# A change to a kernel

A Trainium2 kernel in raw Bass. Each change is traced through the code before it is run; then its result is given, and at the end why.

## The inputs

From the reference program:

~~~python
kernel_name = 'mk_dlrm_tower_d1_rec_r8_1bdcd7'
~~~

The reference program's inputs, by name, type and shape:

~~~text
dense_ctx: float32 [1024, 16]
ids: int32 [1024, 39]
tbl_0: float32 [1250, 16]
tbl_1: float32 [1250, 16]
tbl_2: float32 [12500, 16]
tbl_3: float32 [1000, 16]
tbl_4: float32 [12500, 16]
tbl_5: float32 [1000, 16]
tbl_6: float32 [1000, 16]
tbl_7: float32 [1250, 16]
tbl_8: float32 [1000, 16]
tbl_9: float32 [12500, 16]
tbl_10: float32 [1250, 16]
tbl_11: float32 [1250, 16]
tbl_12: float32 [1000, 16]
tbl_13: float32 [12500, 16]
tbl_14: float32 [1000, 16]
tbl_15: float32 [1000, 16]
tbl_16: float32 [12500, 16]
tbl_17: float32 [1250, 16]
tbl_18: float32 [1000, 16]
tbl_19: float32 [1250, 16]
tbl_20: float32 [12500, 16]
tbl_21: float32 [125000, 16]
tbl_22: float32 [1000, 16]
tbl_23: float32 [12500, 16]
tbl_24: float32 [12500, 16]
tbl_25: float32 [1250, 16]
tbl_26: float32 [12500, 16]
tbl_27: float32 [1250, 16]
tbl_28: float32 [12500, 16]
tbl_29: float32 [125000, 16]
tbl_30: float32 [125000, 16]
tbl_31: float32 [12500, 16]
tbl_32: float32 [125000, 16]
tbl_33: float32 [125000, 16]
tbl_34: float32 [1250, 16]
tbl_35: float32 [12500, 16]
tbl_36: float32 [125000, 16]
tbl_37: float32 [125000, 16]
tbl_38: float32 [12500, 16]
W_top1: float32 [272, 512]
b_top1: float32 [512]
W_top2: float32 [512, 256]
b_top2: float32 [256]
W_top3: float32 [256, 1]
L0_rec_w0: float32 [39, 39, 128]
L0_rec_w1: float32 [39, 64, 128]
L0_rec_w2: float32 [39, 64, 128]
L0_rec_b0: float32 [128]
L0_rec_b1: float32 [128]
L0_rec_b2: float32 [128]
~~~

## The kernel

This version passes the check below. Parts that the changes do not touch are left out, as marked.

~~~python
import concourse.bass as bass
from concourse import mybir
from contextlib import ExitStack
BATCH, FIELDS, DIM = 1024, 39, 16
LAYER = 128
NEXT = LAYER // 2
BLOCK = 64
BLOCKS = BATCH // BLOCK
COLS = BLOCK * DIM
BANK = 512
PAIRS = (FIELDS + 1) // 2
SHIFTS = FIELDS // 2 + 1
PER = 3
T0 = -(-SHIFTS // PER)
T1 = -(-FIELDS * NEXT // 128)
ROWS0 = PER * FIELDS
LAST0 = (SHIFTS - PER * (T0 - 1)) * FIELDS
REPEATS = 5
SROWS = REPEATS * FIELDS
STEP = 2 * T1 + T0
REST = T1 - T0
SHIFT = [11 * t % FIELDS for t in range(T1)]
TWIN = T1 - 1
assert sorted((SHIFT[t] + 25 * half) % FIELDS for t in range(T1) for half in range(2)) == sorted([0] + [*range(FIELDS)])
TOP1, TOP2 = 512, 256
TILES1, TILES2 = TOP1 // 128, TOP2 // 128
HALVES = BATCH // BANK
AT_ONCE = 128 // DIM
GROUPS = -(-PAIRS // AT_ONCE)
KINDS = ["GFDGDFF", "GFDGF" * 2 + "GFHGF" + "GFDGF", "GGDGF" + "GFDGF" + "GFHGF" + "GFDGF"]
SHORT = 12
TILES = [list(range(T0)),
         list(range(T0)) + list(range(T0, T0 + 5)) + [TWIN] + list(range(T0 + 5, TWIN)),
         list(range(T0, T1)) + list(range(T0))]
assert all(ts[SHORT] == TWIN for ts in TILES[1:])
assert all(k.count("H") == 1 and k[SHORT] == "H" for k in KINDS[1:])
SPLITS = [[t for t, k in enumerate(ks) if k != "F"] for ks in KINDS]
FULLS = [[t for t, k in enumerate(ks) if k == "F"] for ks in KINDS]
SPLIT_AT = [0, len(SPLITS[0]), len(SPLITS[0]) + len(SPLITS[1])]
FULL_AT = [0, len(FULLS[0]), len(FULLS[0]) + len(FULLS[1])]
N_SPLIT = sum(map(len, SPLITS))
N_FULL = sum(map(len, FULLS))
PRODS, PARTS = 6, 4
ORDER = [(1, t) for t in range(T1)] + [(0, t) for t in range(T0)] + [(2, t) for t in range(T1)]
L1, L0, L2 = 0, T1, T1 + T0
KIND = [KINDS[l][t] for l, t in ORDER]
def rows(l, t):
    if l == 0:
        return ROWS0 if t < T0 - 1 else LAST0
    return 128
def field_at(l, t, p):
    shift = SHIFT[TILES[l][t]]
    if l and TILES[l][t] == TWIN:
        p = p % NEXT
    return (p + shift) % FIELDS
def tile_slot(parity, tile):
    return parity * T0 + tile if tile < T0 else T0 + tile
PROLOGUE = -1
LAST = BLOCKS - 1
def is_step(n, m):
    return isinstance(n, int) and n == m
def executed(n):
    js = range(L0, L2) if is_step(n, PROLOGUE) else range(STEP)
    return [j for j in js if not (is_step(n, LAST) and L0 <= j < L2)]
def reached(n, j, kinds):
    of_step = sum(k in kinds for k in KIND)
    if is_step(n, PROLOGUE):
        return sum(KIND[i] in kinds for i in range(L0, j + 1))
    prologue = sum(k in kinds for k in KINDS[0])
    if j < 0:
        return n * of_step + prologue - sum(k in kinds for k in KIND[STEP + j + 1:])
    return n * of_step + prologue + sum(KIND[i] in kinds for i in executed(n) if i <= j)
def earlier(n, j):
    return [i for i in reversed(executed(n)) if i < j] + list(range(-1, -STEP - 1, -1))
def product_slot(j):
    return j % PRODS
def product_before(n, j):
    return next(i for i in earlier(n, j) if product_slot(i % STEP) == product_slot(j))
def part_slot(j):
    return sum(k != "F" for k in KIND[:j]) % PARTS
def parts_before(n, j):
    return next(i for i in earlier(n, j) if KIND[i] != "F" and part_slot(i % STEP) == part_slot(j))
def build(nc, ids, base, table, w0, w0t, w1, w2, b0, b1, b2, dense, wt1, bt1, wt2, bt2, wt3, out):
    f32, f32r, i32 = mybir.dt.float32, mybir.dt.float32r, mybir.dt.int32
    ALU = mybir.AluOpType
    ACT = mybir.ActivationFunctionType
    AX = mybir.AxisListType
    x0_rows = nc.dram_tensor("x0_rows", [BLOCKS, SROWS, COLS], f32, kind="Internal").ap()
    with ExitStack() as ctx:
        def sb(name, shape, dt=f32):
            return ctx.enter_context(nc.sbuf_tensor(name, shape, dt))
        def ps(name):
            return ctx.enter_context(nc.psum_tensor(name, [128, COLS], f32))
        def sem(name):
            return ctx.enter_context(nc.semaphore(name))
        rows_idx = sb("rows_idx", [128, BLOCKS * PAIRS], i32)
        base_sb = sb("base_sb", [128, BLOCKS * PAIRS], i32)
        block_idx = [sb(f"block_idx{p}", [128, PAIRS], i32) for p in range(2)]
        emb = [sb(f"emb{p}", [128, PAIRS * DIM]) for p in range(2)]
        ident = sb("ident", [128, 128])
        x0T = sb("x0T", [128, GROUPS, 128])
        stack_at = nc.sbuf_base
        x0_stack = sb("x0_stack", [128, COLS])
        SLOTS = 2 * T0 + REST
        x0_tiles = sb("x0_tiles", [128, SLOTS, COLS])
        prod_at = nc.sbuf_base
        prod = sb("prod", [128, PRODS, COLS])
        lo = nc.alloc_sbuf_tensor_at("lo", [128, PRODS, COLS], f32r, offset=prod_at)
        hi = sb("hi", [128, PARTS, COLS], f32r)
        direct01 = sb("direct01", [128, COLS])
        direct2 = sb("direct2", [128, COLS])
        logit01 = sb("logit01", [128, BLOCK + BATCH])
        logit2 = sb("logit2", [128, BLOCK + BATCH])
        wfull = sb("wfull", [128, N_FULL, LAYER])
        whi = sb("whi", [128, N_SPLIT, LAYER], f32r)
        wlo = sb("wlo", [128, N_SPLIT, LAYER], f32r)
        bias = sb("bias", [LAYER, 3])
        wt3_sb = sb("wt3_sb", [128, TOP2 // 128])
        bt1_sb = sb("bt1_sb", [128, TOP1 // 128])
        bt2_sb = sb("bt2_sb", [128, TOP2 // 128])
        acc = [ps("acc0"), ps("acc1")]
        xk = [ps("xk0"), ps("xk1")]
        STAGED = -(-(N_SPLIT + len(FULLS[0]) + T0) * LAYER // COLS)
        stage = x0_tiles[:, SLOTS - STAGED:SLOTS, :].rearrange("p t c -> p (t c)").rearrange("p (w s) -> p w s", s=LAYER)
        w_stage = stage[:, 0:N_SPLIT, :]
        w0f_stage = stage[:, N_SPLIT:N_SPLIT + len(FULLS[0]), :]
        w0t_stage = stage[:, N_SPLIT + len(FULLS[0]):N_SPLIT + len(FULLS[0]) + T0, :]
        pairs_r = nc.alloc_sbuf_tensor_at("pairs_r", [128, 1 + SLOTS, COLS], f32r, offset=stack_at)
        tiles_r = pairs_r[:, 1:, :]
        wt1_sb = x0_tiles[:, 0, :].rearrange("p (t n) -> p t n", n=TOP1)
        wt2_sb = x0_tiles[:, 1, :].rearrange("p (t n) -> p t n", n=TOP2)
        dense_sb = x0_tiles[0:DIM, 2, 0:BATCH]
        wt1d_sb = x0_tiles[0:DIM, 3, 0:TOP1]
        wt1_hi, wt1_lo = (pairs_r[:, p, :].rearrange("p (t n) -> p t n", n=TOP1) for p in (5, 6))
        wt2_hi, wt2_lo = (pairs_r[:, p, :].rearrange("p (t n) -> p t n", n=TOP2) for p in (7, 0))
        own = tile_slot(LAST % 2, 0)
# ... lines 137 to 153 left out
        tile_loaded = [sem(f"tile_loaded{q}") for q in range(SLOTS)]
        w0_loaded = sem("w0_loaded")
        w0_cleared = sem("w0_cleared")
        w0_summed = sem("w0_summed")
        w12_loaded = sem("w12_loaded")
        whi_ready = sem("whi_ready")
        wlo_ready = sem("wlo_ready")
        top_loaded = sem("top_loaded")
        bias_loaded = sem("bias_loaded")
        product_ready = sem("product_ready")
        hi_ready = sem("hi_ready")
        lo_ready_d = sem("lo_ready_d")
        lo_ready_g = sem("lo_ready_g")
        tile_used = sem("tile_used")
        xk_ready = [sem(f"xk{p}_ready") for p in range(2)]
        z_evacuated = [sem(f"z{l}_evacuated") for l in range(3)]
        direct2_cleared = sem("direct2_cleared")
        direct01_summed = sem("direct01_summed")
        direct2_summed = sem("direct2_summed")
        top_rounded = sem("top_rounded")
# ... lines 174 to 185 left out
        def each_step(eng, step):
            with eng.Fori(0, BLOCKS // 2 - 1) as g:
                step(2 * g, 0)
                step(2 * g + 1, 1)
            step(LAST - 1, 0)
            step(LAST, 1)
        def top_bank(layer, c, m):
            bank = lambda z, i: z[:, i * BANK:(i + 1) * BANK]
            free, busy = accumulator(0, LAST % 2), accumulator(1, LAST % 2)
            if layer == 3:
                return bank(busy, c)
            places = ((free, xk[0]), (busy, xk[1])) if layer == 1 else ((free,), (xk[0],))
            return bank(places[c][m // 2], m % 2)
        def past_end(n, ahead):
            return isinstance(n, int) and n + ahead > LAST
        def accumulator(l, parity):
            return acc[1 - parity if l == 0 else parity]
        @block.sync
        def _(sp):
            def load_weights():
                n = len(SPLITS[0])
                sp.dma_start(w_stage[0:ROWS0, 0:n, :], w0[:, 0:n, :]).then_inc(w0_loaded, 16)
                sp.dma_start(w0f_stage[0:ROWS0, 0:len(FULLS[0]) - 1, :], w0[:, n:T0 - 1, :]).then_inc(w0_loaded, 16)
                sp.dma_start(w0f_stage[0:LAST0, len(FULLS[0]) - 1, :], w0[0:LAST0, T0 - 1, :]).then_inc(w0_loaded, 16)
# ... lines 210 to 222 left out
            def load_top():
                sp.dma_start(wt1_sb[0:NEXT, 0, :], wt1[NEXT:2 * NEXT, :]).then_inc(top_loaded, 16)
                sp.dma_start(wt1_sb[NEXT:128, 0, :], wt1[0:NEXT, :]).then_inc(top_loaded, 16)
                sp.dma_start(wt1_sb[:, 1, :], wt1[128:256, :]).then_inc(top_loaded, 16)
                sp.dma_start(wt1d_sb, wt1[256:256 + DIM, :]).then_inc(top_loaded, 16)
                sp.dma_start(wt2_sb, wt2.rearrange("(t p) n -> p t n", p=128)).then_inc(top_loaded, 16)
                sp.dma_start(wt3_sb[:, :], wt3).then_inc(top_loaded, 16)
                sp.dma_start(bt1_sb[:, :], bt1).then_inc(top_loaded, 16)
                sp.dma_start(bt2_sb[:, :], bt2).then_inc(top_loaded, 16)
                sp.dma_start(dense_sb, dense).then_inc(top_loaded, 16)
            def rows_ap(m, row, dims):
                return bass.AP(x0_rows.tensor, (m * SROWS + row) * COLS, dims)
            def write_rows(m):
                sp.wait_ge(rows_copied, m + 1)
                sp.nop(nofuse=True)
                for g in range(GROUPS):
                    first = g * AT_ONCE
                    for half in range(2):
                        fields = min(AT_ONCE, (PAIRS, FIELDS - PAIRS)[half] - first)
                        sp.dma_start(rows_ap(m, half * PAIRS + first, [[BLOCK, fields * DIM], [1, BLOCK]]),
                                     x0T[0:fields * DIM, g, half * BLOCK:(half + 1) * BLOCK]
                                     ).then_inc(rows_written, 16)
            def repeat_rows(m):
                sp.wait_ge(rows_written, 6 * 16 * (m + 1))
                sp.nop(nofuse=True)
                sp.dma_start(rows_ap(m, FIELDS, [[COLS, FIELDS], [FIELDS * COLS, REPEATS - 1], [1, COLS]]),
                             rows_ap(m, 0, [[COLS, FIELDS], [0, REPEATS - 1], [1, COLS]])
                             ).then_inc(rows_repeated, 16)
            def load_stack(m):
                sp.wait_ge(rows_repeated, 16 * (m + 1))
                sp.nop(nofuse=True)
                for g in range(PER):
                    sp.dma_start(x0_stack[g * FIELDS:(g + 1) * FIELDS, :], rows_ap(m, g, [[COLS, FIELDS], [1, COLS]])
                                 ).then_inc(stack_loaded, 16)
            def load_tile(m, parity, tile):
                slot = tile_slot(parity, tile)
                if tile == TWIN:
                    for half in range(2):
                        sp.dma_start(x0_tiles[half * NEXT:(half + 1) * NEXT, slot, :],
                                     rows_ap(m, SHIFT[tile], [[COLS, NEXT], [1, COLS]])
                                     ).then_inc(tile_loaded[slot], 16)
                else:
                    sp.dma_start(x0_tiles[:, slot, :], rows_ap(m, SHIFT[tile], [[COLS, 128], [1, COLS]])
                                 ).then_inc(tile_loaded[slot], 16)
            sp.dma_start(rows_idx[:, :], ids).then_inc(ids_loaded, 16)
            sp.dma_start(base_sb[:, :], base).then_inc(ids_loaded, 16)
            load_weights()
            write_rows(0)
            repeat_rows(0)
            load_stack(0)
            for tile in range(T1):
                if tile_slot(0, tile) == SLOTS - STAGED:
                    sp.wait_ge(wlo_ready, 3)
                load_tile(0, 0, tile)
            write_rows(1)
            repeat_rows(1)
            sp.wait_ge(product_ready, T0)
            load_stack(1)
            for tile in range(T0):
                load_tile(1, 1, tile)
            def step(n, parity):
                if not past_end(n, 2):
                    write_rows(n + 2)
                if not past_end(n, 1):
                    for t in range(REST):
                        sp.wait_ge(product_ready, reached(n, L2 + t, "FDGH"))
                        sp.nop(nofuse=True)
                        load_tile(n + 1, 1 - parity, TILES[2][t])
                        if t == 0 and not past_end(n, 2):
                            repeat_rows(n + 2)
                            load_stack(n + 2)
                if not past_end(n, 2):
                    for t in range(REST, T1):
                        sp.wait_ge(product_ready, reached(n, L2 + t, "FDGH"))
                        sp.nop(nofuse=True)
                        load_tile(n + 2, parity, TILES[2][t])
                elif not past_end(n, 1):
                    sp.wait_ge(product_ready, reached(n, STEP - 1, "FDGH"))
                    load_top()
            each_step(sp, step)
            sp.wait_ge(y_ready, 2)
            sp.dma_start(out.rearrange("b o -> o b"), y_sb).then_inc(y_stored, 16)
            sp.wait_ge(y_stored, 16)
        @block.gpsimd
        def _(pool):
            def take_indices(m, parity, reuse=True):
                if reuse:
                    pool.wait_ge(rows_gathered[parity], 8 * PAIRS * (m - parity))
                pool.nop(nofuse=True)
                nc.gpsimd.tensor_copy(block_idx[parity][:, :], rows_idx[:, bass.ds(m * PAIRS, PAIRS)]
                                      ).then_inc(idx_ready, 1)
                pool.wait_ge(idx_ready, m + 1)
                if reuse:
                    pool.wait_ge(rows_transposed, m - 1)
                pool.nop(nofuse=True)
            def gather(parity, start, stop):
                for i in range(start, stop):
                    pool.indirect_dma_start(
                        out=emb[parity][:, i * DIM:(i + 1) * DIM], out_offset=None, in_=table,
                        in_offset=bass.IndirectOffsetOnAxis(ap=block_idx[parity][:, i:i + 1], axis=0),
                    ).then_inc(rows_gathered[parity], 16)
            def subtract(n, j):
                r = rows(*ORDER[j])
                pool.wait_ge(hi_ready, reached(n, j, "DGH"))
                nc.gpsimd.tensor_tensor(lo[0:r, product_slot(j), :], prod[0:r, product_slot(j), :],
                                        hi[0:r, part_slot(j), :].bitcast(f32), ALU.subtract).then_inc(lo_ready_g, 1)
            nc.gpsimd.memset(ident[:, :], 0.0).then_inc(ident_zero, 1)
            pool.wait_ge(ids_loaded, 32)
            nc.gpsimd.tensor_tensor(rows_idx[:, :], rows_idx[:, :], base_sb[:, :], ALU.add).then_inc(idx_added, 1)
            pool.wait_ge(idx_added, 1)
            take_indices(0, 0, reuse=False)
            gather(0, 0, PAIRS)
            pool.wait_ge(ident_zero, 1)
            nc.gpsimd.affine_select(out=ident[:, :], in_=ident[:, :], compare_op=ALU.not_equal, fill=1.0, base=0,
                                    pattern=[[-1, 128]], channel_multiplier=1).then_inc(ident_ready, 1)
            take_indices(1, 1, reuse=False)
            gather(1, 0, 14)
            def split_top():
                for i, (w, w_hi, w_lo) in enumerate(((wt1_sb, wt1_hi, wt1_lo), (wt2_sb, wt2_hi, wt2_lo))):
                    pool.wait_ge(top_rounded, i + 1)
                    nc.gpsimd.tensor_tensor(w_lo, w, w_hi.bitcast(f32), ALU.subtract).then_inc(top_split, 1)
            def split_logits():
                for i, logit in enumerate((logit01, logit2)):
                    pool.wait_ge(logits_rounded, i + 1)
                    nc.gpsimd.tensor_tensor(logits_r[0][:, i, BANK:], logit[:, BLOCK:BLOCK + BANK],
                                            logits_r[0][:, i, 0:BANK].bitcast(f32), ALU.subtract
                                            ).then_inc(logits_split[0], 1)
            def split_top1(first, last):
                for m in range(first, last):
                    pool.wait_ge(top1_rounded, m + 1)
                    nc.gpsimd.tensor_tensor(top1_lo[0][:, m, :], top1[0][:, m, :], top1_hi[0][:, m, :].bitcast(f32),
                                            ALU.subtract).then_inc(top1_split[0], 1)
            def layer(n, l, m=None, parity=0, gathers=(0, 0)):
                at, tiles = (L0, L1, L2)[l], [t for t, k in enumerate(KINDS[l]) if k == "G"]
                start, stop = gathers
                if past_end(n, 1):
                    after = {} if l == 1 else {3: split_top, 8: split_logits, 15: lambda: split_top1(0, 1),
                                               18: lambda: split_top1(1, TILES1)}
                else:
                    after = {}
                between = max(1, len(tiles) - (2 if l == 1 else 0))
                for i, t in enumerate(tiles):
                    subtract(n, at + t)
                    if t in after:
                        after[t]()
                    if m is not None and i < between:
                        gather(parity, start + i * (stop - start) // between,
                               start + (i + 1) * (stop - start) // between)
            GATHERS = {0: (0, 4), 2: (4, 12), 1: (12, PAIRS)}
# ... lines 372 to 375 left out
            def step(n, parity):
                m = None if past_end(n, 3) else n + 3
                if m is not None:
                    take_indices(m, 1 - parity)
                if not past_end(n, 1):
                    layer(n, 0, m, 1 - parity, GATHERS[0])
                layer(n, 2, m, 1 - parity, GATHERS[2])
                if not past_end(n, 1):
                    layer(n + 1, 1, m, 1 - parity, GATHERS[1])
# ... lines 385 to 390 left out
        def _(act):
            def copy_rows(m, source, reuse=True):
                act.wait_ge(rows_transposed, m + 1)
                if reuse:
                    act.wait_ge(rows_written, 6 * 16 * m)
                whole, rest = GROUPS - 1, (PAIRS - (GROUPS - 1) * AT_ONCE) * DIM
                nc.scalar.activation(x0T[:, 0:whole, :], source[:, 0:whole * 128], ACT.Copy)
                nc.scalar.activation(x0T[0:rest, whole, :], source[0:rest, whole * 128:GROUPS * 128],
                                     ACT.Copy).then_inc(rows_copied, 1)
            def relu(dst, src, l, first, last):
                return nc.scalar.activation(dst, src, ACT.Relu, bias=bias[first:last, l:l + 1])
            def evacuate(l, m, z, done, copied=None, reuse=True):
                if copied is not None:
                    act.wait_ge(rows_copied, copied)
                act.wait_ge(tile_used, done)
                if l == 0:
                    relu(xk[0][0:NEXT, :], z[0:NEXT, :], 0, 0, NEXT)
                    relu(xk[0][NEXT:128, :], z[0:NEXT, :], 0, 0, NEXT).then_inc(xk_ready[0], 1)
                    if reuse:
                        act.wait_ge(direct01_summed, m)
                    last = relu(direct01[NEXT:128, :], z[NEXT:128, :], 0, NEXT, 128)
                elif l == 1:
                    relu(xk[1][0:NEXT, :], z[NEXT:128, :], 1, NEXT, 128)
                    relu(xk[1][NEXT:128, :], z[NEXT:128, :], 1, NEXT, 128).then_inc(xk_ready[1], 1)
                    return
                else:
                    act.wait_ge(direct2_summed, m + 1)
                    last = relu(direct2[:, :], z[:, :], 2, 0, 128)
                last.then_inc(z_evacuated[l], 1)
            def evacuate_direct1(z):
                relu(direct01[0:NEXT, :], z[0:NEXT, :], 1, 0, NEXT).then_inc(z_evacuated[1], 1)
            def round_hi(n, start, stop):
                for j in range(start, stop):
                    if KIND[j] != "F":
                        r = rows(*ORDER[j])
                        act.wait_ge(product_ready, reached(n, j, "FDGH"))
                        if not is_step(n, PROLOGUE) or SPLITS[0].index(ORDER[j][1]) >= PARTS:
                            act.wait_ge(tile_used, reached(n, parts_before(n, j), "FDGH"))
                        nc.scalar.activation(hi[0:r, part_slot(j), :], prod[0:r, product_slot(j), :],
                                             ACT.Copy).then_inc(hi_ready, 1)
            def round_top():
                act.wait_ge(top_loaded, 9 * 16)
                nc.scalar.activation(wt1_hi, wt1_sb, ACT.Copy).then_inc(top_rounded, 1)
                nc.scalar.activation(wt2_hi, wt2_sb, ACT.Copy).then_inc(top_rounded, 1)
            def round_logits(c):
                if c == 0:
                    act.wait_ge(top_split, 2)
                samples = slice(BLOCK + c * BANK, BLOCK + (c + 1) * BANK)
                act.wait_ge(direct01_summed, (c + 1) * BANK // BLOCK)
                nc.scalar.activation(logits_r[c][:, 0, 0:BANK], logit01[:, samples], ACT.Copy
                                     ).then_inc(logits_rounded, 1)
                act.wait_ge(direct2_summed, (c + 1) * BANK // BLOCK + 1)
                nc.scalar.activation(logits_r[c][:, 1, 0:BANK], logit2[:, samples], ACT.Copy
                                     ).then_inc(logits_rounded, 1)
            def relu_top1(c, start, stop):
                for m in range(start, stop):
                    act.wait_ge(top1_done, c * TILES1 + m + 1)
                    z = top_bank(1, c, m)
                    nc.scalar.activation(top1[c][:, m, :], z, ACT.Relu, bias=bt1_sb[:, m:m + 1])
                    nc.scalar.activation(top1_hi[c][:, m, :], z, ACT.Relu, bias=bt1_sb[:, m:m + 1]
                                         ).then_inc(top1_rounded, 1)
            def relu_top2(c):
                for m in range(TILES2):
                    act.wait_ge(top2_done, c * TILES2 + m + 1)
                    nc.scalar.activation(top2[:, m, c * BANK:(c + 1) * BANK], top_bank(2, c, m), ACT.Relu,
                                         bias=bt2_sb[:, m:m + 1]).then_inc(top2_ready, 1)
            def copy_y(c):
                act.wait_ge(y_done, c + 1)
                nc.scalar.activation(y_sb[:, c * BANK:(c + 1) * BANK], top_bank(3, c, 0)[0:1, :], ACT.Copy
                                     ).then_inc(y_ready, 1)
            act.sem_inc(z_evacuated[2], 1)
            for l in range(3):
                act.wait_ge((w0_summed, w12_loaded, w12_loaded)[l], (1, 64, 64)[l])
                n, r = len(SPLITS[l]), rows(l, 0)
                nc.scalar.activation(whi[0:r, SPLIT_AT[l]:SPLIT_AT[l] + n, :],
                                     w_stage[0:r, SPLIT_AT[l]:SPLIT_AT[l] + n, :], ACT.Copy).then_inc(whi_ready, 1)
            act.wait_ge(bias_loaded, 48)
            copy_rows(0, xk[0], reuse=False)
            round_hi(PROLOGUE, L0, L2)
            evacuate(0, 0, accumulator(0, 1), T0, copied=1, reuse=False)
            copy_rows(1, xk[1])
            XK1_AFTER, DIRECT1_AFTER, COPY_AFTER = 3, 4, 5
            Z0_AFTER, Z2_AFTER = 5, 4
            TOP_AFTER, TOP1_AFTER = (2, 7), 13
            round_hi(0, L1, L1 + Z2_AFTER)
            def step(n, parity):
                z1, z0, z2 = (accumulator(l, parity) for l in (1, 0, 2))
                if past_end(n, 1):
                    round_hi(n, L1 + Z2_AFTER, L0)
                    evacuate(1, n, z1, reached(n, L0 - 1, "FDGH"))
                    evacuate_direct1(z1)
                    round_hi(n, L2, L2 + TOP_AFTER[0])
                    round_top()
                    round_hi(n, L2 + TOP_AFTER[0], L2 + TOP_AFTER[1])
                    round_logits(0)
                    round_hi(n, L2 + TOP_AFTER[1], L2 + TOP1_AFTER)
                    for m in range(TILES1):
                        relu_top1(0, m, m + 1)
                        round_hi(n, L2 + TOP1_AFTER + 2 * m, min(STEP, L2 + TOP1_AFTER + 2 * m + 2))
                    evacuate(2, n, z2, reached(n, STEP - 1, "FDGH"))
                    return
                round_hi(n, L1 + Z2_AFTER, L0 + XK1_AFTER)
                evacuate(1, n, z1, reached(n, L0 - 1, "FDGH"), copied=2)
                round_hi(n, L0 + XK1_AFTER, L0 + DIRECT1_AFTER)
                evacuate_direct1(z1)
                round_hi(n, L0 + DIRECT1_AFTER, L0 + COPY_AFTER)
                if not past_end(n, 2):
                    copy_rows(n + 2, xk[0])
                round_hi(n, L0 + COPY_AFTER, L2 + Z0_AFTER)
                evacuate(0, n + 1, z0, reached(n, L2 - 1, "FDGH"), copied=None if past_end(n, 2) else n + 3)
                round_hi(n, L2 + Z0_AFTER, STEP)
                round_hi(n + 1, L1, L1 + Z2_AFTER)
                evacuate(2, n, z2, reached(n, STEP - 1, "FDGH"))
            each_step(act, step)
            round_logits(1)
            relu_top2(0)
            relu_top1(1, 0, TILES1)
            copy_y(0)
            relu_top2(1)
            copy_y(1)
        @block.vector
        def _(dve):
            nc.vector.memset(w0t_stage[:, 0, :], 0.0).then_inc(w0_cleared, 1)
            nc.vector.memset(direct2[:, :], 0.0).then_inc(direct2_cleared, 1)
            dve.wait_ge(direct2_cleared, 1)
            dve.wait_ge(w0_loaded, 6 * 16)
            n, f = len(SPLITS[0]), len(FULLS[0])
            nc.vector.tensor_tensor(wfull[0:ROWS0, 0:f - 1, :], w0f_stage[0:ROWS0, 0:f - 1, :],
                                    w0t_stage[0:ROWS0, n:T0 - 1, :], ALU.add)
            nc.vector.tensor_tensor(wfull[0:LAST0, f - 1, :], w0f_stage[0:LAST0, f - 1, :],
                                    w0t_stage[0:LAST0, T0 - 1, :], ALU.add)
            nc.vector.tensor_tensor(w_stage[0:ROWS0, 0:n, :], w_stage[0:ROWS0, 0:n, :],
                                    w0t_stage[0:ROWS0, 0:n, :], ALU.add).then_inc(w0_summed, 1)
            dve.wait_ge(w0_summed, 1)
            for l in range(3):
                dve.wait_ge(whi_ready, l + 1)
                part = slice(SPLIT_AT[l], SPLIT_AT[l] + len(SPLITS[l]))
                r = rows(l, 0)
                nc.vector.tensor_tensor(wlo[0:r, part, :], w_stage[0:r, part, :], whi[0:r, part, :].bitcast(f32),
                                        ALU.subtract).then_inc(wlo_ready, 1)
            def product(n, parity, j):
                l, t = ORDER[j]
                r = rows(l, t)
                if not is_step(n, PROLOGUE) or j - L0 >= PRODS:
                    dve.wait_ge(tile_used, reached(n, product_before(n, j), "FDGH"))
                tile = x0_tiles[0:r, tile_slot(1 - parity if l == 0 else parity, TILES[l][t]), :]
                in0, in1 = (x0_stack[0:r, :], tile) if l == 0 else (tile, xk[l - 1][0:r, :])
                nc.vector.tensor_tensor(prod[0:r, product_slot(j), :], in0, in1, ALU.mult).then_inc(product_ready, 1)
            def subtract(n, j):
                r = rows(*ORDER[j])
                dve.wait_ge(hi_ready, reached(n, j, "DGH"))
                if KIND[j] == "H":
                    half = hi[NEXT:128, part_slot(j), :]
                    nc.vector.tensor_tensor(half, prod[NEXT:128, product_slot(j), :], half.bitcast(f32),
                                            ALU.subtract).then_inc(lo_ready_d, 1)
                    return
                nc.vector.tensor_tensor(lo[0:r, product_slot(j), :], prod[0:r, product_slot(j), :],
                                        hi[0:r, part_slot(j), :].bitcast(f32), ALU.subtract).then_inc(lo_ready_d, 1)
            DELAY = 2
            def tiles(n, parity, start, stop):
                for j in range(start, stop):
                    l, t = ORDER[j]
                    if l == 0:
                        if t == 0:
                            dve.wait_ge(stack_loaded, PER * 16 * (n + 2))
                        dve.wait_ge(tile_loaded[tile_slot(1 - parity, TILES[0][t])], 8 * (n + parity) + 16)
                    if l > 0 and t == 0:
                        dve.wait_ge(xk_ready[l - 1], n + 1)
                    if l == 1 and TILES[1][t] >= T0:
                        dve.wait_ge(tile_loaded[tile_slot(parity, TILES[1][t])],
                                    (32 if TILES[1][t] == TWIN else 16) * (n + 1))
                    product(n, parity, j)
# ... lines 563 to 566 left out
                    if l == 2 and t == 3:
                        dve.wait_ge(z_evacuated[1], n + 1)
                        sum_direct01(n)
                for j in range(stop - DELAY, stop):
                    if KIND[j] in "DH":
                        subtract(n, j)
            def sum_over_d(dst, src, column):
                return nc.vector.tensor_reduce(dst[:, bass.ds(column, BLOCK)],
                                               src[:, :].rearrange("p (d s) -> p s d", d=DIM), AX.X, ALU.add)
            def sum_direct01(m):
                sum_over_d(logit01, direct01, BLOCK * m + BLOCK).then_inc(direct01_summed, 1)
            def sum_direct2(n):
                dve.wait_ge(z_evacuated[2], n + 1)
                sum_over_d(logit2, direct2, BLOCK * n).then_inc(direct2_summed, 1)
            tiles(PROLOGUE, 1, L0, L2)
            def step(n, parity):
                if past_end(n, 1):
                    tiles(n, parity, L1, L0)
                    tiles(n, parity, L2, STEP)
                else:
                    tiles(n, parity, L1, STEP)
            each_step(dve, step)
            sum_direct2(BLOCKS)
            for i, logit in enumerate((logit01, logit2)):
                dve.wait_ge(logits_rounded, 2 + i + 1)
                nc.vector.tensor_tensor(logits_r[1][:, i, BANK:], logit[:, BLOCK + BANK:BLOCK + BATCH],
                                        logits_r[1][:, i, 0:BANK].bitcast(f32), ALU.subtract
                                        ).then_inc(logits_split[1], 1)
            for m in range(TILES1):
                dve.wait_ge(top1_rounded, TILES1 + m + 1)
                nc.vector.tensor_tensor(top1_lo[1][:, m, :], top1[1][:, m, :], top1_hi[1][:, m, :].bitcast(f32),
                                        ALU.subtract).then_inc(top1_split[1], 1)
        @block.tensor
        def _(pe):
            def transpose_rows(m, parity, target):
                pe.wait_ge(rows_gathered[parity], 8 * PAIRS * (m + 2 - parity))
                pe.nop(nofuse=True)
                for g in range(GROUPS):
                    width = min(128, PAIRS * DIM - g * 128)
                    last = nc.tensor.transpose(target[0:width, g * 128:(g + 1) * 128],
                                               emb[parity][:, g * 128:g * 128 + width], ident[:, :])
                last.then_inc(rows_transposed, 1)
            def contract(n, start, stop, z, between=None):
                columns = [slice(c * BANK, (c + 1) * BANK) for c in range(COLS // BANK)]
                def multiply(j, weights, part, first, last, r=None):
                    r = r or rows(*ORDER[j])
                    for c in columns:
                        for i, w in enumerate(weights):
                            mm = nc.tensor.matmul(z[:, c], w[0:r], part[0:r, c], start=first and i == 0,
                                                  stop=last and i == len(weights) - 1)
                    return mm
                def lo_part(j, tiles):
                    l, t = ORDER[j]
                    w = SPLIT_AT[l] + SPLITS[l].index(t)
                    part = hi[:, part_slot(j), :] if KIND[j] == "H" else lo[:, product_slot(j), :]
                    if KIND[j] in "DH":
                        pe.wait_ge(lo_ready_d, reached(n, j, "DH"))
                    else:
                        pe.wait_ge(lo_ready_g, reached(n, j, "G"))
                    multiply(j, [whi[:, w, :]], part, False, False).then_inc(tile_used, tiles)
                assert KIND[stop - 1] == "F"
                late = None
                for j in range(start, stop):
                    l, t = ORDER[j]
                    if j == stop - 1 and late is not None:
                        lo_part(late, 1)
                        late = None
                    if KIND[j] == "F":
                        w = FULL_AT[l] + FULLS[l].index(t)
                        pe.wait_ge(product_ready, reached(n, j, "FDGH"))
                        mm = multiply(j, [wfull[:, w, :]], prod[:, product_slot(j), :], j == start, j == stop - 1)
                        if late is None:
                            mm.then_inc(tile_used, 1)
                        else:
                            lo_part(late, 2)
                            late = None
                    else:
                        w = SPLIT_AT[l] + SPLITS[l].index(t)
                        pe.wait_ge(hi_ready, reached(n, j, "DGH"))
                        if KIND[j] == "H":
                            multiply(j, [wlo[:, w, :]], hi[:, part_slot(j), :], False, False, r=NEXT)
                        else:
                            multiply(j, [whi[:, w, :], wlo[:, w, :]], hi[:, part_slot(j), :], j == start, False)
                        if late is not None:
                            lo_part(late, 1)
                        late = j
                    if between and between[0] == j:
                        between[1]()
            def top_layer1(c):
                pe.wait_ge(logits_split[c], 2)
                if c == 0:
                    pe.wait_ge(top_split, 2)
                for m in range(TILES1):
                    ms = slice(m * 128, (m + 1) * 128)
# ... lines 661 to 668 left out
            def top_layer2(c):
                for m in range(TILES2):
                    ms = slice(m * 128, (m + 1) * 128)
                    z = top_bank(2, c, m)
                    for k in range(TILES1):
                        if m == 0:
                            pe.wait_ge(top1_split[c], k + 1)
                        nc.tensor.matmul(z, wt2_hi[:, k, ms], top1_hi[c][:, k, :], start=k == 0, stop=False)
                        nc.tensor.matmul(z, wt2_lo[:, k, ms], top1_hi[c][:, k, :], start=False, stop=False)
                        last = nc.tensor.matmul(z, wt2_hi[:, k, ms], top1_lo[c][:, k, :], start=False,
                                                stop=k == TILES1 - 1)
                    last.then_inc(top2_done, 1)
            def top_layer3(c):
                pe.wait_ge(top1_rounded, TILES1 + c + 1)
                for k in range(TILES2):
                    pe.wait_ge(top2_ready, c * TILES2 + k + 1)
                    last = nc.tensor.matmul(top_bank(3, c, 0)[0:1, :], wt3_sb[:, k:k + 1],
                                            top2[:, k, c * BANK:(c + 1) * BANK],
                                            start=(k == 0), stop=(k == TILES2 - 1))
                last.then_inc(y_done, 1)
            pe.wait_ge(ident_ready, 1)
            transpose_rows(0, 0, xk[0])
            pe.wait_ge(wlo_ready, 1)
# ... lines 692 to 694 left out
            def step(n, parity):
                pe.wait_ge(z_evacuated[0], n + 1)
                contract(n, L1, L0, accumulator(1, parity))
                if not past_end(n, 1):
                    pe.wait_ge(z_evacuated[2], n + 1)
                    contract(n, L0, L2, accumulator(0, parity), None if past_end(n, 2) else
                             (L0 + 1, lambda: transpose_rows(n + 2, parity, xk[0])))
                pe.wait_ge(z_evacuated[1], n + 1)
                contract(n, L2, STEP, accumulator(2, parity), (L2 + 10, lambda: top_layer1(0)) if past_end(n, 1) else None)
# ... lines 704 to 709 left out
def kernel(**inputs):
# ... lines 711 to 714 left out
    def a(name):
        return np.asarray(inputs[name])
# ... lines 717 to 725 left out
    def by_tile(w, l):
        p = np.arange(128)
        return np.concatenate([w[field_at(l, t, p), p % NEXT] for t in SPLITS[l] + FULLS[l]])
# ... lines 729 to 750 left out
    aps = [nc.dram_tensor(n, v.shape, mb.dt.from_np(v.dtype), kind="ExternalInput").ap() for n, v in arrays.items()]
    out = nc.dram_tensor("out", (BATCH, 1), mb.dt.float32, kind="ExternalOutput").ap()
# ... lines 753 to 756 left out
~~~

## The check

Each version is built for the chip and then run in the instruction-level simulator with its race detector on. The run must end, and the outputs must be finite and agree with the reference within bounds. A version can fail by a data race, a semaphore race, a deadlock, NaN or inf, wrong values, a read of memory that it has not written, or a refusal by the build. The simulator fills memory that was never written with NaN and refuses most reads of bytes that still belong to an earlier tile.

## Change 1, to the kernel above

~~~diff
--- before.py
+++ after.py
@@ -27,7 +27,7 @@
 HALVES = BATCH // BANK
 AT_ONCE = 128 // DIM
 GROUPS = -(-PAIRS // AT_ONCE)
-KINDS = ["GFDGDFF", "GFDGF" * 2 + "GFHGF" + "GFDGF", "GGDGF" + "GFDGF" + "GFHGF" + "GFDGF"]
+KINDS = ["GFFGFFF", "GFAGF" * 2 + "GFHGF" + "GFFGF", "GGAGF" + "GFAGF" + "GFHGF" + "GFAGF"]
 SHORT = 12
 TILES = [list(range(T0)),
          list(range(T0)) + list(range(T0, T0 + 5)) + [TWIN] + list(range(T0 + 5, TWIN)),
@@ -40,10 +40,12 @@
 FULL_AT = [0, len(FULLS[0]), len(FULLS[0]) + len(FULLS[1])]
 N_SPLIT = sum(map(len, SPLITS))
 N_FULL = sum(map(len, FULLS))
-PRODS, PARTS = 6, 4
+PRODS, PARTS, NEGATIVES = 6, 4, 2
 ORDER = [(1, t) for t in range(T1)] + [(0, t) for t in range(T0)] + [(2, t) for t in range(T1)]
 L1, L0, L2 = 0, T1, T1 + T0
 KIND = [KINDS[l][t] for l, t in ORDER]
+SUMMED = [j for j, k in enumerate(KIND) if k == "A"]
+assert not any(L0 <= j < L2 for j in SUMMED)
 def rows(l, t):
     if l == 0:
         return ROWS0 if t < T0 - 1 else LAST0
@@ -80,6 +82,10 @@
     return sum(k != "F" for k in KIND[:j]) % PARTS
 def parts_before(n, j):
     return next(i for i in earlier(n, j) if KIND[i] != "F" and part_slot(i % STEP) == part_slot(j))
+def negative_slot(j):
+    return SUMMED.index(j) % NEGATIVES
+def negative_before(n, j):
+    return next(i for i in earlier(n, j) if i <= -6 or KIND[i] == "A" and negative_slot(i % STEP) == negative_slot(j))
 def build(nc, ids, base, table, w0, w0t, w1, w2, b0, b1, b2, dense, wt1, bt1, wt2, bt2, wt3, out):
     f32, f32r, i32 = mybir.dt.float32, mybir.dt.float32r, mybir.dt.int32
     ALU = mybir.AluOpType
@@ -94,7 +100,6 @@
         def sem(name):
             return ctx.enter_context(nc.semaphore(name))
         rows_idx = sb("rows_idx", [128, BLOCKS * PAIRS], i32)
-        base_sb = sb("base_sb", [128, BLOCKS * PAIRS], i32)
         block_idx = [sb(f"block_idx{p}", [128, PAIRS], i32) for p in range(2)]
         emb = [sb(f"emb{p}", [128, PAIRS * DIM]) for p in range(2)]
         ident = sb("ident", [128, 128])
@@ -107,6 +112,7 @@
         prod = sb("prod", [128, PRODS, COLS])
         lo = nc.alloc_sbuf_tensor_at("lo", [128, PRODS, COLS], f32r, offset=prod_at)
         hi = sb("hi", [128, PARTS, COLS], f32r)
+        negative = sb("negative", [128, NEGATIVES, COLS], f32r)
         direct01 = sb("direct01", [128, COLS])
         direct2 = sb("direct2", [128, COLS])
         logit01 = sb("logit01", [128, BLOCK + BATCH])
@@ -127,6 +133,7 @@
         w0t_stage = stage[:, N_SPLIT + len(FULLS[0]):N_SPLIT + len(FULLS[0]) + T0, :]
         pairs_r = nc.alloc_sbuf_tensor_at("pairs_r", [128, 1 + SLOTS, COLS], f32r, offset=stack_at)
         tiles_r = pairs_r[:, 1:, :]
+        base_sb = nc.alloc_sbuf_tensor_at("base_sb", [128, BLOCKS * PAIRS], i32, offset=stack_at)
         wt1_sb = x0_tiles[:, 0, :].rearrange("p (t n) -> p t n", n=TOP1)
         wt2_sb = x0_tiles[:, 1, :].rearrange("p (t n) -> p t n", n=TOP2)
         dense_sb = x0_tiles[0:DIM, 2, 0:BATCH]
@@ -164,6 +171,8 @@
         hi_ready = sem("hi_ready")
         lo_ready_d = sem("lo_ready_d")
         lo_ready_g = sem("lo_ready_g")
+        negative_ready = sem("negative_ready")
+        lo_summed = [sem(f"lo_summed{a}") for a in range(len(SUMMED))]
         tile_used = sem("tile_used")
         xk_ready = [sem(f"xk{p}_ready") for p in range(2)]
         z_evacuated = [sem(f"z{l}_evacuated") for l in range(3)]
@@ -285,7 +294,7 @@
                     write_rows(n + 2)
                 if not past_end(n, 1):
                     for t in range(REST):
-                        sp.wait_ge(product_ready, reached(n, L2 + t, "FDGH"))
+                        sp.wait_ge(product_ready, reached(n, L2 + t, "FDGHA"))
                         sp.nop(nofuse=True)
                         load_tile(n + 1, 1 - parity, TILES[2][t])
                         if t == 0 and not past_end(n, 2):
@@ -293,11 +302,11 @@
                             load_stack(n + 2)
                 if not past_end(n, 2):
                     for t in range(REST, T1):
-                        sp.wait_ge(product_ready, reached(n, L2 + t, "FDGH"))
+                        sp.wait_ge(product_ready, reached(n, L2 + t, "FDGHA"))
                         sp.nop(nofuse=True)
                         load_tile(n + 2, parity, TILES[2][t])
                 elif not past_end(n, 1):
-                    sp.wait_ge(product_ready, reached(n, STEP - 1, "FDGH"))
+                    sp.wait_ge(product_ready, reached(n, STEP - 1, "FDGHA"))
                     load_top()
             each_step(sp, step)
             sp.wait_ge(y_ready, 2)
@@ -323,9 +332,14 @@
                     ).then_inc(rows_gathered[parity], 16)
             def subtract(n, j):
                 r = rows(*ORDER[j])
-                pool.wait_ge(hi_ready, reached(n, j, "DGH"))
+                pool.wait_ge(hi_ready, reached(n, j, "DGHA"))
                 nc.gpsimd.tensor_tensor(lo[0:r, product_slot(j), :], prod[0:r, product_slot(j), :],
                                         hi[0:r, part_slot(j), :].bitcast(f32), ALU.subtract).then_inc(lo_ready_g, 1)
+            def sum_lo(n, j):
+                pool.wait_ge(negative_ready, reached(n, j, "A"))
+                pool.nop(nofuse=True)
+                pool.dma_start(out=negative[:, negative_slot(j), :], in_=prod[:, product_slot(j), :],
+                               accum_op=ALU.add).then_inc(lo_summed[SUMMED.index(j)], 16)
             nc.gpsimd.memset(ident[:, :], 0.0).then_inc(ident_zero, 1)
             pool.wait_ge(ids_loaded, 32)
             nc.gpsimd.tensor_tensor(rows_idx[:, :], rows_idx[:, :], base_sb[:, :], ALU.add).then_inc(idx_added, 1)
@@ -353,7 +367,7 @@
                     nc.gpsimd.tensor_tensor(top1_lo[0][:, m, :], top1[0][:, m, :], top1_hi[0][:, m, :].bitcast(f32),
                                             ALU.subtract).then_inc(top1_split[0], 1)
             def layer(n, l, m=None, parity=0, gathers=(0, 0)):
-                at, tiles = (L0, L1, L2)[l], [t for t, k in enumerate(KINDS[l]) if k == "G"]
+                at, tiles = (L0, L1, L2)[l], [t for t, k in enumerate(KINDS[l]) if k in "GA"]
                 start, stop = gathers
                 if past_end(n, 1):
                     after = {} if l == 1 else {3: split_top, 8: split_logits, 15: lambda: split_top1(0, 1),
@@ -362,7 +376,10 @@
                     after = {}
                 between = max(1, len(tiles) - (2 if l == 1 else 0))
                 for i, t in enumerate(tiles):
-                    subtract(n, at + t)
+                    if KINDS[l][t] == "G":
+                        subtract(n, at + t)
+                    else:
+                        sum_lo(n, at + t)
                     if t in after:
                         after[t]()
                     if m is not None and i < between:
@@ -423,11 +440,15 @@
                 for j in range(start, stop):
                     if KIND[j] != "F":
                         r = rows(*ORDER[j])
-                        act.wait_ge(product_ready, reached(n, j, "FDGH"))
+                        act.wait_ge(product_ready, reached(n, j, "FDGHA"))
                         if not is_step(n, PROLOGUE) or SPLITS[0].index(ORDER[j][1]) >= PARTS:
-                            act.wait_ge(tile_used, reached(n, parts_before(n, j), "FDGH"))
+                            act.wait_ge(tile_used, reached(n, parts_before(n, j), "FDGHA"))
                         nc.scalar.activation(hi[0:r, part_slot(j), :], prod[0:r, product_slot(j), :],
                                              ACT.Copy).then_inc(hi_ready, 1)
+                        if KIND[j] == "A":
+                            act.wait_ge(tile_used, reached(n, negative_before(n, j), "FDGHA"))
+                            nc.scalar.activation(negative[:, negative_slot(j), :], prod[:, product_slot(j), :],
+                                                 ACT.Copy, scale=-1.0).then_inc(negative_ready, 1)
             def round_top():
                 act.wait_ge(top_loaded, 9 * 16)
                 nc.scalar.activation(wt1_hi, wt1_sb, ACT.Copy).then_inc(top_rounded, 1)
@@ -477,7 +498,7 @@
                 z1, z0, z2 = (accumulator(l, parity) for l in (1, 0, 2))
                 if past_end(n, 1):
                     round_hi(n, L1 + Z2_AFTER, L0)
-                    evacuate(1, n, z1, reached(n, L0 - 1, "FDGH"))
+                    evacuate(1, n, z1, reached(n, L0 - 1, "FDGHA"))
                     evacuate_direct1(z1)
                     round_hi(n, L2, L2 + TOP_AFTER[0])
                     round_top()
@@ -487,20 +508,20 @@
                     for m in range(TILES1):
                         relu_top1(0, m, m + 1)
                         round_hi(n, L2 + TOP1_AFTER + 2 * m, min(STEP, L2 + TOP1_AFTER + 2 * m + 2))
-                    evacuate(2, n, z2, reached(n, STEP - 1, "FDGH"))
+                    evacuate(2, n, z2, reached(n, STEP - 1, "FDGHA"))
                     return
                 round_hi(n, L1 + Z2_AFTER, L0 + XK1_AFTER)
-                evacuate(1, n, z1, reached(n, L0 - 1, "FDGH"), copied=2)
+                evacuate(1, n, z1, reached(n, L0 - 1, "FDGHA"), copied=2)
                 round_hi(n, L0 + XK1_AFTER, L0 + DIRECT1_AFTER)
                 evacuate_direct1(z1)
                 round_hi(n, L0 + DIRECT1_AFTER, L0 + COPY_AFTER)
                 if not past_end(n, 2):
                     copy_rows(n + 2, xk[0])
                 round_hi(n, L0 + COPY_AFTER, L2 + Z0_AFTER)
-                evacuate(0, n + 1, z0, reached(n, L2 - 1, "FDGH"), copied=None if past_end(n, 2) else n + 3)
+                evacuate(0, n + 1, z0, reached(n, L2 - 1, "FDGHA"), copied=None if past_end(n, 2) else n + 3)
                 round_hi(n, L2 + Z0_AFTER, STEP)
                 round_hi(n + 1, L1, L1 + Z2_AFTER)
-                evacuate(2, n, z2, reached(n, STEP - 1, "FDGH"))
+                evacuate(2, n, z2, reached(n, STEP - 1, "FDGHA"))
             each_step(act, step)
             round_logits(1)
             relu_top2(0)
@@ -532,13 +553,13 @@
                 l, t = ORDER[j]
                 r = rows(l, t)
                 if not is_step(n, PROLOGUE) or j - L0 >= PRODS:
-                    dve.wait_ge(tile_used, reached(n, product_before(n, j), "FDGH"))
+                    dve.wait_ge(tile_used, reached(n, product_before(n, j), "FDGHA"))
                 tile = x0_tiles[0:r, tile_slot(1 - parity if l == 0 else parity, TILES[l][t]), :]
                 in0, in1 = (x0_stack[0:r, :], tile) if l == 0 else (tile, xk[l - 1][0:r, :])
                 nc.vector.tensor_tensor(prod[0:r, product_slot(j), :], in0, in1, ALU.mult).then_inc(product_ready, 1)
             def subtract(n, j):
                 r = rows(*ORDER[j])
-                dve.wait_ge(hi_ready, reached(n, j, "DGH"))
+                dve.wait_ge(hi_ready, reached(n, j, "DGHA"))
                 if KIND[j] == "H":
                     half = hi[NEXT:128, part_slot(j), :]
                     nc.vector.tensor_tensor(half, prod[NEXT:128, product_slot(j), :], half.bitcast(f32),
@@ -619,7 +640,10 @@
                     l, t = ORDER[j]
                     w = SPLIT_AT[l] + SPLITS[l].index(t)
                     part = hi[:, part_slot(j), :] if KIND[j] == "H" else lo[:, product_slot(j), :]
-                    if KIND[j] in "DH":
+                    if KIND[j] == "A":
+                        part = negative[:, negative_slot(j), :]
+                        pe.wait_ge(lo_summed[SUMMED.index(j)], 16 * (n + 1))
+                    elif KIND[j] in "DH":
                         pe.wait_ge(lo_ready_d, reached(n, j, "DH"))
                     else:
                         pe.wait_ge(lo_ready_g, reached(n, j, "G"))
@@ -633,7 +657,7 @@
                         late = None
                     if KIND[j] == "F":
                         w = FULL_AT[l] + FULLS[l].index(t)
-                        pe.wait_ge(product_ready, reached(n, j, "FDGH"))
+                        pe.wait_ge(product_ready, reached(n, j, "FDGHA"))
                         mm = multiply(j, [wfull[:, w, :]], prod[:, product_slot(j), :], j == start, j == stop - 1)
                         if late is None:
                             mm.then_inc(tile_used, 1)
@@ -642,7 +666,7 @@
                             late = None
                     else:
                         w = SPLIT_AT[l] + SPLITS[l].index(t)
-                        pe.wait_ge(hi_ready, reached(n, j, "DGH"))
+                        pe.wait_ge(hi_ready, reached(n, j, "DGHA"))
                         if KIND[j] == "H":
                             multiply(j, [wlo[:, w, :]], hi[:, part_slot(j), :], False, False, r=NEXT)
                         else:
~~~

### Trace

1. The diff, hunk by hunk.
- `KINDS`: layer 0 `D` tiles 2 and 4 become `F`; layer 1 tiles 2 and 7 become `A`, tile 17 becomes `F`; layer 2 tiles 2, 7, 17 become `A`.
- `NEGATIVES`, `SUMMED`, `negative_slot`, `negative_before`: slot functions for a new f32r buffer `negative` [128, 2, 1024].
- `base_sb` moves onto the address of `x0_stack`.
- New semaphores `negative_ready` and `lo_summed[a]`.
- SP: wait counts take kind `A`.
- Pool: `sum_lo` issues an accumulating DMA; `layer` walks `GA`; the `hi_ready` count takes `A`.
- ACT: counts change; `negative` is written for `A` tiles.
- DVE: counts change.
- PE: `lo_part` of an `A` tile reads `negative`; counts change.

2. Shapes. T0=7, T1=20, STEP=47, L0=20, L2=27. Splits are 2, 11, 13 (N_SPLIT 26, was 29); fulls are 5, 9, 7 (21, was 18). STAGED = ceil(38·128/1024) = 5, as before (39 gave 5), so the staging slots stay 22 to 26. In the layer 0 weights n=2 and f=5: `w0f_stage[0:ROWS0, 0:f-1]` has 4 tiles and `w0t_stage[..., n:T0-1]` is 2:6, also 4. The last full is tile 6 with 78 rows, written with LAST0. These agree. The host packing and the other weight loads are left out.

3. Does it fit? Per partition: rows_idx 1280, block_idx 160, emb 2560, ident 512, x0T 1536, stack 4096, tiles 27·4096 = 110592, prod 24576, hi 16384, negative 8192, direct 8192, logits 8704, weights (21+52)·512 = 37376, small 44. Sum 224204 of 229376, leaving 5172. The version before is 218828, already above the 212992 left by a 16 KiB DMA scratch, so the printed kernel cannot reserve that much. Construction lines are left out. A 4096-byte scratch gives 228300, which fits, while keeping `base_sb` separate would give 229580, which would not. That fits the reason for the move, but the limit itself stays unseen.

4. `base_sb` over `x0_stack`: can `load_stack(0)` overwrite it early? Pool reads it in the add that increments `idx_added`, and waits for it before any gather. The chain is gathers, `rows_gathered`, transpose, `rows_transposed`, ACT copy, `rows_copied`, `rows_written`, `rows_repeated`, then `load_stack`. `sp.wait_ge(rows_repeated, 16 * (m + 1))` closes both write-after-read and write-after-write.

5. Slots of `negative`. SUMMED = [2, 7, 29, 34, 44], slots 0,1,0,1,0. For j=2 the scan reaches i=-3 (tile 44, slot 0): wait 47n+5, which is 5 at n=0 after a prologue of 7. For j=7 the scan stops at -6, later than the true user 34 (-13), hence stricter. For j=29, 34, 44 it finds 2, 7, 29. At n=15, tiles 20 to 26 are not executed and the same results hold. No reuse is missed.

6. Does `tile_used` cover the DMA's reads? `sum_lo` waits `negative_ready` at 5n + position, then reads `prod` and reads and writes `negative`. PE waits `lo_summed[...] >= 16 * (n + 1)` before the matmul whose completion raises `tile_used`. DVE overwrites that `prod` slot only after `tile_used` of `product_before`, and ACT the `negative` slot likewise. The Trainium skill's DMA page warns that an accumulate holds nothing between its read and its write and needs a semaphore wait against other accesses; these waits stand on both sides.

7. Semaphore race on `lo_summed`? Each index has one DMA per step. The next needs `negative_ready` of step n+1, which follows a product that waited for `tile_used` beyond PE's wait. Thus only one increment group is in flight, and 16·(n+1) is the full total, 256 at n=15. Prologue tiles hold no `A`, so n+1 is the right count.

8. `hi` slots. 26 splits modulo 4 leave 2, so the boundary is checked. Tile 0 uses slot 0 after tile 44; tile 2 slot 1 after 45; tile 3 slot 2 after 40. Tile 20 has slot 3 after 12, tile 23 slot 0. At n=0 tile 0 waits 5, but ACT already waited 7 in the first evacuation. At n=15 tile 27 (slot 1) finds 15. The scan function gives all of these.

9. Deadlock at the boundary? ACT runs `round_hi(n + 1, L1, L1 + 4)` before `evacuate(2, n)`. It needs 44 and 45 of step n used. PE raises 44 at j=45, and 45 by `lo_part(late, 1)` at j=46; both need only Pool work on 44 and 45, which precedes layer 1 of n+1 in Pool order. DVE products 0 to 3 wait for 42 to 45. No evacuation of layer 2 is needed, so no cycle. Mid-step, tiles 27 to 30 wait for hi users 15, 18, 20, 23, all used before the layer 0 evacuation. ACT's wait on `negative` for j=2 matches tile 44, which DVE already waited for.

10. Waits that vanish with D→F in layers 0 and 1: ACT no longer waits for products 22, 24, 17. `evacuate(1)` still waits `tile_used` through 19; `copy_rows` waits `rows_transposed`; PE issues the transpose at tile 21, after its `product_ready` wait there, so layer 1 readers of `xk[0]` are done. Layer 2's split positions are unchanged, so ACT's implied waits before the top-layer writes in the last step remain.

11. Counts elsewhere. `lo_ready_d` gets only the H tiles 12 and 39, two per step, matching `reached(n, j, "DH")`. Layer 2 on Pool now has 12 tiles: keys 3, 8, 15, 18 remain `G`; gathers 4 to 12 divide over 12 turns completely. Layer 1 has 10 tiles, 8 turns for 8 gathers. Layer 0 keeps two. The `DELAY` lines in `tiles` and the Pool prologue are partly left out.

12. Rows and legality. `A` lies only in layers with 128 rows, so full-partition accesses are initialised. The accumulate and the f32 to f32r cast are both SWDGE features in the DMA page, and it is issued by Pool; 1024 elements per partition are under the 2048 limit. Whether the two combine with f32r is not stated by the Trainium skill. ACT Copy with scale -1 fits the engine's formula.

13. Values: ACT writes -round(prod), the DMA adds prod, giving the low part; PE multiplies it by `whi` exactly as for `G`. `F` replacements use full fp32. The error does not grow.

14. Weighing: no ordering fault was found. The riskiest access is the accumulating DMA into `negative`, closed by the `negative_ready` wait before and the `lo_summed` wait after. What remains is space with an unseen limit and acceptance of an f32r accumulate. The forecast is a pass.

Verdict before the run: it passes the check (chance of passing: 77 in 100).

### Result

The version passed the check. It also gave the right result on a Trainium2 chip.

## Why change 1 passed

A near version read memory that it had not written, or went out of bounds:

~~~text
RuntimeError: Attempt to read data for sbuf tensor lo_49 (id: 17) accessed memory that's potentially conflicting with
  - prod (line 94, 
~~~

From that version to this one (the hunks that bear on the fault; 11 others are left out):

~~~diff
--- before.py
+++ after.py
@@ -111,4 +113,5 @@
         lo = nc.alloc_sbuf_tensor_at("lo", [128, PRODS, COLS], f32r, offset=prod_at)
         hi = sb("hi", [128, PARTS, COLS], f32r)
+        negative = sb("negative", [128, NEGATIVES, COLS], f32r)
         direct01 = sb("direct01", [128, COLS])
         direct2 = sb("direct2", [128, COLS])
@@ -334,10 +337,8 @@
                                         hi[0:r, part_slot(j), :].bitcast(f32), ALU.subtract).then_inc(lo_ready_g, 1)
             def sum_lo(n, j):
-                l, t = ORDER[j]
-                r = rows(l, t)
-                pool.wait_ge(hi_ready, reached(n, j, "DGHA"))
+                pool.wait_ge(negative_ready, reached(n, j, "A"))
                 pool.nop(nofuse=True)
-                pool.dma_start(out=lo[0:r, product_slot(j), :], in_=hi[0:r, part_slot(j), :],
-                               accum_op=ALU.add).then_inc(lo_summed[SUMMED_AT[l] + SUMMED[l].index(t)], 16)
+                pool.dma_start(out=negative[:, negative_slot(j), :], in_=prod[:, product_slot(j), :],
+                               accum_op=ALU.add).then_inc(lo_summed[SUMMED.index(j)], 16)
             nc.gpsimd.memset(ident[:, :], 0.0).then_inc(ident_zero, 1)
             pool.wait_ge(ids_loaded, 32)
@@ -443,6 +444,10 @@
                         if not is_step(n, PROLOGUE) or SPLITS[0].index(ORDER[j][1]) >= PARTS:
                             act.wait_ge(tile_used, reached(n, parts_before(n, j), "FDGHA"))
-                        nc.scalar.activation(hi[0:r, part_slot(j), :], prod[0:r, product_slot(j), :], ACT.Copy,
-                                             scale=-1.0 if KIND[j] == "A" else 1.0).then_inc(hi_ready, 1)
+                        nc.scalar.activation(hi[0:r, part_slot(j), :], prod[0:r, product_slot(j), :],
+                                             ACT.Copy).then_inc(hi_ready, 1)
+                        if KIND[j] == "A":
+                            act.wait_ge(tile_used, reached(n, negative_before(n, j), "FDGHA"))
+                            nc.scalar.activation(negative[:, negative_slot(j), :], prod[:, product_slot(j), :],
+                                                 ACT.Copy, scale=-1.0).then_inc(negative_ready, 1)
             def round_top():
                 act.wait_ge(top_loaded, 9 * 16)
@@ -645,5 +642,6 @@
                     part = hi[:, part_slot(j), :] if KIND[j] == "H" else lo[:, product_slot(j), :]
                     if KIND[j] == "A":
-                        pe.wait_ge(lo_summed[SUMMED_AT[l] + SUMMED[l].index(t)], 16 * (n + (2 if l == 0 else 1)))
+                        part = negative[:, negative_slot(j), :]
+                        pe.wait_ge(lo_summed[SUMMED.index(j)], 16 * (n + 1))
                     elif KIND[j] in "DH":
                         pe.wait_ge(lo_ready_d, reached(n, j, "DH"))
~~~

The likeliest break was the new accumulating DMA, because an accumulate reads its destination before it writes it. Here the destination is `negative[:, negative_slot(j), :]`. ACT fills those bytes under that same name with `scale=-1.0` and increments `negative_ready`, and `pool.wait_ge(negative_ready, reached(n, j, "A"))` stands before the DMA. The source is `prod`, which DVE wrote as `prod`. PE takes `negative` only after `lo_summed` reaches `16 * (n + 1)`, so the low part has landed, and `tile_used` guards both slots' reuse.

The near version accumulated into `lo[0:r, product_slot(j), :]` from a negated `hi`. `lo` lies at `offset=prod_at`, so the operand to be read held bytes that DVE had written as `prod`. The message refuses a read of `lo_49` as conflicting with `prod`. It does not name the instruction; likely it is the accumulate's read of its destination. The rule, from the message and the stated check, is that for most reads the bytes must be read under the name that last wrote them. The `G` tiles keep it: a subtract reads `prod` and writes `lo` before PE reads `lo`. Whether the near version would be right on a chip is not run.

The trace in hindsight. The forecast was right. Step 6 decided it, with both waits around the DMA; step 5's reuse counts (47n+5 for tile 2, and 2, 7, 29 for tiles 29, 34, 44) recount correctly. The gap is in steps 6 and 12: neither asks under which name the accumulate's destination was written, the point on which the near version failed. Step 3's sum, 224204 bytes, recounts, but the limit rested on left-out construction lines; the result settles that the buffers fit. It also settles step 12's doubt about accumulating into f32r, and step 11's about the partly left-out `tiles` and Pool prologue.

To carry over. When a compute subtract is replaced by an accumulating DMA, treat the destination as a read too, and check that its bytes were last written under the very name used, not through an overlapping tensor. Then check a wait before the DMA and one on its full increment after it.
